# A change to a kernel

A Trainium2 kernel in raw Bass. Each change is traced through the code before it is run; then its result is given, and at the end why.

## The inputs

From the reference program:

~~~python
kernel_name = 'mk_decoder_preln_d4_seqx_r8_30cd80'
~~~

The reference program's inputs, by name, type and shape:

~~~text
x: float32 [8, 128, 256]
ctx_2048: float32 [8, 128, 256]
mask_BxS2_if1: int32 [8, 128]
mask_BxS2_bk0: bool [8, 128]
L0_attn_Wu: float32 [256, 256]
L0_attn_bu: float32 [256]
L0_attn_Wv: float32 [256, 256]
L0_attn_bv: float32 [256]
L0_attn_Wg1: float32 [64, 256]
L0_attn_bg1: float32 [64]
L0_attn_Wg2: float32 [256, 64]
L0_attn_bg2: float32 [256]
L0_attn_conv_w: float32 [256, 1, 3]
L0_attn_conv_b: float32 [256]
L0_xattn_w: float32 [256]
L0_xattn_u: float32 [256]
L0_ffn_router_w: float32 [32, 256]
L0_ffn_gate_w: float32 [32, 96, 256]
L0_ffn_up_w: float32 [32, 96, 256]
L0_ffn_down_w: float32 [32, 256, 96]
L1_attn_Wq: float32 [256, 256]
L1_attn_Wk: float32 [256, 64]
L1_attn_Wv: float32 [256, 64]
L1_attn_Wo: float32 [256, 256]
L1_xattn_wq: float32 [256, 2048]
L1_xattn_wk: float32 [256, 512]
L1_xattn_wv: float32 [256, 512]
L1_xattn_wo: float32 [2048, 256]
L1_xattn_wk_ctx: float32 [256, 512]
L1_xattn_wv_ctx: float32 [256, 512]
L1_xattn_q_norm_w: float32 [128]
L1_xattn_k_norm_w: float32 [128]
L1_ffn_gate_w: float32 [256, 8]
L1_ffn_gate_b: float32 [8]
L1_ffn_expert_w: float32 [8, 256, 256]
L1_ffn_expert_b: float32 [8, 256]
L2_attn_W_in: float32 [256, 1288]
L2_attn_conv_w: float32 [768, 4]
L2_attn_conv_b: float32 [768]
L2_attn_dt_bias: float32 [8]
L2_attn_A_log: float32 [8]
L2_attn_D_param: float32 [8]
L2_attn_norm_w: float32 [512]
L2_attn_W_out: float32 [512, 256]
L2_xattn_w_q: float32 [256, 256]
L2_xattn_w_k: float32 [64, 256]
L2_xattn_w_v: float32 [64, 256]
L2_xattn_w_o: float32 [256, 256]
L2_xattn_b_o: float32 [256]
L2_ffn_w_gate: float32 [1024, 256]
L2_ffn_w_up: float32 [1024, 256]
L2_ffn_w_down: float32 [256, 1024]
L3_attn_in_proj_w: float32 [2112, 256]
L3_attn_conv1d_weight: float32 [1536, 1, 4]
L3_attn_conv1d_bias: float32 [1536]
L3_attn_z_bias: float32 [512]
L3_attn_D: float32 [64]
L3_attn_out_proj_w: float32 [256, 512]
L3_ffn_Wr: float32 [16, 256]
L3_ffn_br: float32 [16]
L3_ffn_W1: float32 [1024, 256]
L3_ffn_W2: float32 [256, 1024]
~~~

## The kernel

This version passes the check below. Parts that the changes do not touch are left out, as marked.

~~~python
from contextlib import ExitStack
import numpy as np
import concourse.bass as bass
from concourse import mybir
P = 128
NB = 8
D = 256
N = NB * P
G = 512
BANKS = 8
NEG = -1e30
LOW, IMM = -3.0e38, -3.3e38
ALU = mybir.AluOpType
ACT = mybir.ActivationFunctionType
AX = mybir.AxisListType
F32 = mybir.dt.float32
BF16 = mybir.dt.bfloat16
CST = dict(ident=128, tri=128, strict=128, ones=128, causal=128, cos1=128, sin1=128,
           cosx=128, sinx=128, nf=512, first=128, blk=4)
VEC = dict(bu=2, bv=2, bg1=1, bg2=2, cw0=6, cb0=2, w=2, u=2, rw0=64, qn=1, kn=1, qns=1, kns=1,
           cw2=24, cb2=6, nw2=4, cw3=48, cb3=12, gate_b=8, dt_bias=8, A_log=8, D2=8, D3=64,
           br=16, z_bias=4, b_o=256, eps5=1, eps6=1, one=1, zero=1)
W_L0A = dict(WuT=512, WvT=512, g1T=128, g2T=256)
W_QUAD = dict(gate_up=4 * 384, down=3 * 256)
W_L1A = dict(q=512, qs=512, k=512, ks=512, v=128, o=512)
W_L1X = dict(q=4096, k=1024, v=1024, kc=1024, vc=1024, o=4096)
W_L1F = dict(gate=16, e=4096)
W_L2A = dict(inp=2 * 1288, out=1024)
W_L2X = dict(q=512, k=512, v=128, o=512)
W_L2F = dict(gate=2048, up=2048, down=2048)
W_L3A = dict(inp=2 * 2112, out=1024)
W_L3F = dict(r=32, w1=2048, w2=2048)
NE = 32
EI = 96
KV, XH = 4, 16
UNITS = NB * 8
ROUNDS = -(-UNITS // 3)
EXP_COLS = 640
QUADS = NE // 4
QUAD_COLS = sum(W_QUAD.values())
QUAD_SLOTS = 4
CHUNKS = 3 * QUADS
L1F_NORM = 21
SUMS_AT = 14
ARENA_A = 5632
ARENA_B = 12288
V_WINDOWS = sum(W_L1A.values())
def offsets(sizes):
    at, out = 0, {}
    for name, n in sizes.items():
        out[name] = (at, at + n)
        at += n
    return out, at
def plans():
    ln = [("ln", g, c) for g in range(2) for c in range(2)]
    out = [("o", bp) for bp in range(4)]
    p = {}
    guv = [[(k, rc, g) for g in range(2) for k in ("gate", "u", "v")] for rc in range(2)]
    p["l0a"] = ln + [("h", g) for g in range(2)] + guv[0] + [("ctx", g, c) for g in range(2) for c in range(2)] + guv[1] + out
    l = list(ln)
    for b in range(NB + 2):
        if b < NB:
            l += [("kc", b), ("vc", b)]
        if b >= 2:
            l += [("kt", b - 2)]
    p["l0x"] = l + out
    l = list(ln) + [("r",), ("rt",)] + [("acc", bp) for bp in range(4)]
    for m in range(CHUNKS):
        l += [(k, m, g) for g in range(2) for k in ("gate", "up")]
        l += [("wt",)] if m == 0 else []
        l += [("wr", q, g) for q in range(QUADS) if m == max(0, 3 * q - 1) for g in range(2)]
    p["l0f"] = l
    first = [[("k", g), ("q", 0, g), ("q", 1, g)] for g in range(2)]
# ... lines 74 to 81 stand in the diff
            l += [("k", w)] if r == 0 else []
            l += [("k2", w)] if r == sums_of_keys_at(w) else []
            l += [("q", w, hh) for hh in queries_at(w, r)]
            l += [("rq", w)] if r == 2 else []
            l += [("v", w // 4, i) for i in values_at(w, r)]
        if 1 <= t < 33:
            l += [("t", t - 1, 0), ("t", t - 1, 1)]
        if 2 <= t < 34:
            l += [("pv", t - 2)]
        if 3 <= t:
            l += [("o", t - 3)]
        if w < 8 and r == 2:
            l += [("rt", w)]
    p["l1x"] = l
    p["l1f"] = ln + [("r",), ("rt",)] + [("e", e, bp) for g in range(2) for e in range(8) for bp in (2 * g, 2 * g + 1)]
    l = ln[:2] + [("c", cc, 0) for cc in range(3)] + ln[2:] + [("c", 3, 0), ("dt",), ("c", 4, 0), ("c", 5, 0)] + \
        [("c", 0, 1), ("c", 1, 1), ("rt",)] + [("c", cc, 1) for cc in range(2, 6)] + \
        [("z", b) for b in range(NB)] + [("x", b) for b in range(NB)]
    for b in range(NB + 4):
        if b < NB:
            l += [("seg", b, 0), ("seg", b, 1), ("cb", b)]
        if 3 <= b < NB + 3:
            l += [("yt", b - 3)]
        if 1 <= b <= NB:
            l += [("y", b - 1)]
        if b >= 4:
            l += [("o", b - 4)]
    p["l2a"] = l
    p["l2x"] = ln + [(k, c, g) for c in range(2) for g in range(2) for k in ("q", "k")] + [("v",), ("mask", 0), ("mask", 1)] + heads_plan(SUMS_AT)
    l = [("qt", g, c) for g in range(2) for c in range(2)] + \
        [(k, b, h) for b in range(NB) for h in range(2) for k in ("gate", "up")]
    for b in range(NB + 1):
        if b < NB:
            l += [("ht", b)]
        if b >= 1:
            l += [("o", b - 1)]
    p["l2f"] = l
    l = ln + [("dt",)]
    for g in range(2):
        l += [("c", cc, g) for cc in range(12)] + [("z", 4 * g + i) for i in range(4)] + [("ea", g)] + \
            [("eb", g, 0), ("eb", g, 1)] + [("x", 4 * g + i) for i in range(4)]
        for t in range(20):
            if t < 16:
                if t % 4 == 0:
                    l += [("cb", g, t // 4, 0), ("cb", g, t // 4, 1)]
                l += [("seg", g, 2 * t), ("seg", g, 2 * t + 1)]
            if t % 2 and 3 <= t < 19:
                l += [("ya", g, (t - 3) // 2), ("yb", g, (t - 3) // 2)]
            if t >= 7 and (t - 7) % 4 == 0:
                l += [("o", 4 * g + (t - 7) // 4)]
    p["l3a"] = l
    p["l3x"] = ln + [("val",), ("s", 0), ("s", 1), ("t", 0), ("t", 1)] + out
    l = ln[:2] + [("h",) + mg for mg in hidden_order()[:2]] + ln[2:] + [("r",), ("rt",)]
    for k in range(2, 16 + 4):
        l += [("h",) + hidden_order()[k]] if k < 16 else []
        l += [("mt",)] if k == 5 else []
        l += [("m",) + mg for mg in masks_at(k)]
    p["l3f"] = l + out
    return p
def heads_plan(sums_at=None):
    l = []
    for r in range(ROUNDS + 5):
        l += [("s", u) for u in round_of(r)]
        if r == sums_at:
            l += [("ws",)]
        l += [("pv", x) for x in range(UNITS // 4) if (4 * x + 3) // 3 + 2 == r]
        l += [("t", u) for u in round_of(r - 1)]
        l += [("o", bp) for bp in range(4) if (16 * bp + 15) // 3 + 4 == r]
    return l
def round_of(r):
    return range(3 * r, min(3 * r + 3, UNITS)) if r >= 0 else ()
def l0f_down(m):
    if m <= CHUNKS - 2:
        return [(m - 1, (0, 1, 2, 3))] if m else []
# ... lines 156 to 161 stand in the diff
    return ((), (), (0, 1), (2, 3))[r] if w == 0 else (r,) if w == 4 else ()
def sums_of_keys_at(w):
    return 2 if w == 0 else 1
def hidden_order():
    return [(0, 0), (1, 0), (0, 1), (1, 1)] + [(m, g) for m in range(2, 8) for g in range(2)]
def masks_at(k):
    return hidden_order()[{6: slice(0, 2), 7: slice(2, 4)}.get(k, slice(k - 4, k - 3) if k >= 8 else slice(0, 0))]
def banks(plan):
    job_of, bank_of, use_of, uses, turn = {}, [], [], [0] * BANKS, 0
    for layer, keys in plan.items():
        kept = []
        for key in keys:
            job_of[(layer,) + key] = len(bank_of)
            while turn % BANKS in kept:
                turn += 1
            kept += [turn % BANKS] if key[0] == "acc" else []
            bank_of.append(turn % BANKS)
            turn += 1
            use_of.append(uses[bank_of[-1]])
            uses[bank_of[-1]] += 1
    return job_of, bank_of, use_of
def build(nc, a, out):
    plan = plans()
    job_of, bank_of, use_of = banks(plan)
    with ExitStack() as ctx:
        def sb(name, cols, dt=F32):
            return ctx.enter_context(nc.sbuf_tensor(name, [P, cols], dt))
        def sem(name):
            return ctx.enter_context(nc.semaphore(name))
        cst_at, ncst = offsets(CST)
        vec_at, nvec = offsets(VEC)
        cst_t, vec_t = sb("cst", ncst), sb("vec", nvec)
        X = sb("X", NB * D)
        XN = sb("XN", NB * D)
        XT = sb("XT", 2 * N)
        C = sb("C", NB * D)
        CT = sb("CT", 2 * N)
        WA, WB = sb("WA", ARENA_A), sb("WB", ARENA_B)
        identb, causalb, onesb = sb("identb", P, BF16), sb("causalb", 4 * P, BF16), sb("onesb", P, BF16)
        small = sb("small", 848)
        WORK = 18432
        work = sb("work", WORK)
        PS = ctx.enter_context(nc.psum_tensor("PS", [P, BANKS * G], F32))
        def cst(name, p0=0, p1=P):
            return cst_t[p0:p1, slice(*cst_at[name])]
        def vec(name, i=None, n=1, p0=0, p1=P):
            lo, hi = vec_at[name]
            return vec_t[p0:p1, lo:hi] if i is None else vec_t[p0:p1, lo + i:lo + i + n]
        mk1 = ctx.enter_context(nc.sbuf_tensor("mk1", [1, N], mybir.dt.int32))
        mk0 = ctx.enter_context(nc.sbuf_tensor("mk0", [1, N // 4], mybir.dt.int32))
        pad1 = ctx.enter_context(nc.sbuf_tensor("pad1", [P, N], BF16))
        pad0 = ctx.enter_context(nc.sbuf_tensor("pad0", [P, N], BF16))
        valid = ctx.enter_context(nc.sbuf_tensor("valid", [1, NB], F32))
        bank_full = [sem(f"bank_full{i}") for i in range(BANKS)]
        bank_free = [sem(f"bank_free{i}") for i in range(BANKS)]
        cst_in, x_in, ctx_in = sem("cst_in"), [sem(f"x_in{g}") for g in range(2)], sem("ctx_in")
        ident_in, vec_in, pick_ready = sem("ident_in"), sem("vec_in"), sem("pick_ready")
        windows_zero = sem("windows_zero")
        expert_b, eb_in = WB[:, 8192:8192 + 8 * D], sem("eb_in")
        wa_in, wb_in = sem("wa_in"), sem("wb_in")
        exp_in = [sem(f"exp_in{i}") for i in range(QUAD_SLOTS)]
        down_done, side_by_side = sem("down_done"), sem("side_by_side")
        y_out = sem("y_out")
        ctx_w_in, kc_in, vc_in = sem("ctx_w_in"), [sem(f"kc_in{i}") for i in range(2)], [sem(f"vc_in{g}") for g in range(2)]
# ... lines 226 to 229 left out
        class Handoff:
            def __init__(self, name):
                self.sem, self.given, self.taken = sem(name), 0, 0
            def give(self):
                self.given += 1
# ... lines 235 to 240 left out
        dve_to_pool, pool_to_dve, pool_own = Handoff("dve_to_pool"), Handoff("pool_to_dve"), sem("pool_own")
        tables_ready, queries_out = sem("tables_ready"), Handoff("queries_out")
        halves_ready, steps_ready, rates_ready = sem("halves_ready"), sem("steps_ready"), sem("rates_ready")
        half_steps, turned, head_squares, head_roots = Handoff("half_steps"), Handoff("turned"), Handoff("head_squares"), Handoff("head_roots")
        to_turn, key_normed, key_rooted = Handoff("to_turn"), Handoff("key_normed"), Handoff("key_rooted")
# ... lines 246 to 251 left out
        def stepper(name):
            own, latest = Handoff(name), []
            def step(to=own):
                if isinstance(to, int):
                    latest[:] = [bank_free[bank_of[to]], use_of[to] + 1]
                else:
                    to.give()
                    latest[:] = [to.sem, to.given]
# ... lines 260 to 275 left out
        sm = lambda lo, n: small[:, lo:lo + n]
# ... lines 277 to 281 left out
        def wk(lo, n, p0=0, p1=P):
            return work[p0:p1, lo:lo + n]
# ... lines 284 to 347 left out
        def l1x_q(w, hh):
            return wk((w % 2) * 2048 + hh * G, G)
# ... lines 350 to 361 left out
        def _(sp):
# ... lines 363 to 398 left out
            def context_keys(w):
# ... lines 400 to 402 left out
                sp.dma_start(l1x_k(w, 0), k_park[4 * g:4 * g + 4, :, kv * P:(kv + 1) * P].rearrange("b d t -> d b t")).then_inc(kc_in[w % 2], 16)
# ... lines 404 to 424 left out
        def _(pool):
# ... lines 426 to 442 left out
            pool.wait_ge(pool_to_dve.sem, pool_to_dve.given)
# ... lines 444 to 450 left out
            pairs = cst("ident").rearrange("p (a b) -> p a b", b=2)
            for k in range(2):
                nc.gpsimd.tensor_copy(r3(exchange, 2)[:, :, k], pairs[:, :, 1 - k]).then_inc(tables_ready, 1)
            pool.wait_ge(tables_ready, 2)
            for c in range(2):
                one = cst("ident", 0, 64)[:, 32 * c:32 * c + 32].rearrange("p (a d) -> p a d", d=8)
                for k in range(4):
                    nc.gpsimd.tensor_copy(spread[c].rearrange("p (a k d) -> p a k d", k=4, d=8)[:, :, k, :], one).then_inc(tables_ready, 1)
            roots()
            for b in range(NB):
                pool.wait_ge(key_squares.sem, key_squares.next())
                nc.gpsimd.tensor_scalar(sm(320 + 4 * b, 4), sm(288 + 4 * b, 4), 1.0 / P, 1e-6, ALU.mult, ALU.add).then_inc(pool_own, 1)
                pool_steps[0] += 1
                pool.wait_ge(pool_own, pool_steps[0])
                nc.gpsimd.tensor_tensor(sm(352 + 4 * b, 4), sm(320 + 4 * b, 4), sm(112, 4), ALU.pow).then_inc(key_roots.sem, key_roots.give())
            roots()
            for q in range(QUADS):
                pool.wait_ge(exp_in[q % QUAD_SLOTS], 80 * (q // QUAD_SLOTS + 1))
                if q >= 2:
                    pool.wait_ge(*full(job_of["l0f", "up", 3 * q - 4, 1]))
                nc.gpsimd.tensor_copy(quad_cols(q).rearrange("p (k e u) -> p k e u", e=4, u=32),
                                      quad(q, "gate_up").rearrange("p (e k u) -> p k e u", e=4, u=32)).then_inc(side_by_side, 1)
            pool.wait_ge(wa_in, 32)
            for k, n in enumerate(("k", "ks")):
                for c in range(2):
                    nc.gpsimd.tensor_copy(r3(keys_beside[:, c * P + k * 64:c * P + k * 64 + 64], 8),
                                          W(WA, W_L1A, n, c * D, (c + 1) * D).rearrange("p (a r d) -> p a r d", r=4, d=8)[:, :, 0, :]).then_inc(tables_ready, 1)
            roots()
            roots()
            def turn(q, cos, sin):
                h = lambda ap, lo: ap[lo:lo + 64]
                t = r3(pool_rot, P)
                bc = lambda ap, lo, n: ap[lo:lo + n, :].unsqueeze(1).to_broadcast([n, 4, P])
                nc.gpsimd.tensor_tensor(h(t, 0), h(q, 64), bc(sin, 64, 64), ALU.mult).then_inc(pool_own, 1)
                nc.gpsimd.tensor_tensor(h(t, 64), h(q, 0), bc(sin, 0, 64), ALU.mult).then_inc(pool_own, 1)
                pool_steps[0] += 2
                pool.wait_ge(pool_own, pool_steps[0])
                nc.gpsimd.tensor_tensor(q, q, bc(cos, 0, P), ALU.mult).then_inc(pool_own, 1)
                pool_steps[0] += 1
                pool.wait_ge(pool_own, pool_steps[0])
                nc.gpsimd.tensor_tensor(q, q, t, ALU.add).then_inc(pool_own, 1)
                pool_steps[0] += 1
                pool.wait_ge(pool_own, pool_steps[0])
            pool.wait_ge(wb_in, 16)
            pool.wait_ge(key_rooted.sem, key_rooted.next())
            for w in range(8):
                kk = l1x_k(w, 1)
                for what in ("k", 0, 1, 2, 3):
                    if not turned_by_dve(w, what):
                        pool.wait_ge(to_turn.sem, to_turn.next())
                        if what == "k":
                            turn(kk, kcos, ksin)
                        else:
                            turn(r3(l1x_q(w, what), P), qcos, qsin)
                pool.wait_ge(key_rooted.sem, key_rooted.next())
                if w == 0:
                    pool.sem_inc(turned.sem, turned.give())
                else:
                    nc.gpsimd.tensor_tensor(kk, kk, r3(l1x_root, P), ALU.mult).then_inc(turned.sem, turned.give())
                lo = w % 4 * 16
                pool.wait_ge(head_squares.sem, head_squares.next())
                nc.gpsimd.tensor_scalar(sm(768 + lo, 16), sm(768 + lo, 16), P * 1e-6, None, ALU.add).then_inc(pool_own, 1)
# ... lines 513 to 518 stand in the diff
            nc.gpsimd.memset(both, 0.0).then_inc(windows_zero, 1)
            pool.wait_ge(windows_zero, 2)
            nc.gpsimd.tensor_copy(tri_halves[0:64, :], cst("tri", 0, 64)[:, 0:64]).then_inc(halves_ready, 1)
            pool.wait_ge(halves_ready, 1)
            nc.gpsimd.tensor_copy(tri_halves[64:128, :], cst("tri", 64, 128)[:, 64:128]).then_inc(halves_ready, 1)
            pool.wait_ge(halves_ready, 2)
            for b in range(NB):
                pool.wait_ge(gate_squares.sem, gate_squares.next())
                nc.gpsimd.tensor_scalar(sm(144 + b, 1), sm(144 + b, 1), 1.0 / 512, 1e-5, ALU.mult, ALU.add).then_inc(pool_own, 1)
                pool_steps[0] += 1
                pool.wait_ge(pool_own, pool_steps[0])
                nc.gpsimd.tensor_tensor(sm(152 + b, 1), sm(144 + b, 1), sm(112, 1), ALU.pow).then_inc(gate_roots.sem, gate_roots.give())
            roots()
            pool.wait_ge(weight_scales, 1)
            done = 0
            for i, n in enumerate(("gate", "up", "down")):
                w = W(WB, W_L2F, n)
                for step in range(3):
                    if done:
                        pool.wait_ge(weights_ready, done)
                    if step == 0:
                        ins = nc.gpsimd.tensor_scalar(w, w, sm(139 + i, 1), MAGIC, ALU.mult, ALU.add)
                    elif step == 1:
                        ins = nc.gpsimd.tensor_scalar(w, w, MAGIC - 1.0, MAGIC + 1.0, ALU.max, ALU.min)
                    else:
                        ins = nc.gpsimd.tensor_scalar(wq[:, i * 2048:(i + 1) * 2048], w, MAGIC, None, ALU.subtract)
                    ins.then_inc(weights_ready, 1)
                    done += 1
            def next_step(ins):
                ins.then_inc(pool_own, 1)
                pool_steps[0] += 1
                pool.wait_ge(pool_own, pool_steps[0])
            for g in range(2):
                pool.wait_ge(dve_to_pool.sem, dve_to_pool.next())
                var, rstd, t = r3(sm(64 + 8 * g, 8), 2)[:, :, 1], sm(88 + 4 * g, 4), sm(116 + 4 * g, 4)
                next_step(nc.gpsimd.tensor_scalar(t, var, 1e-5, None, ALU.add))
                nc.gpsimd.tensor_tensor(rstd, t, sm(112, 4), ALU.pow).then_inc(pool_to_dve.sem, pool_to_dve.give())
                pool.wait_ge(pool_to_dve.sem, pool_to_dve.given)
                next_step(nc.gpsimd.tensor_tensor(t, var, rstd, ALU.mult))
                next_step(nc.gpsimd.tensor_tensor(t, t, rstd, ALU.mult))
                next_step(nc.gpsimd.tensor_scalar(t, t, 1e-6, None, ALU.add))
                nc.gpsimd.tensor_tensor(sm(152 + 4 * g, 4), t, sm(112, 4), ALU.pow).then_inc(rms_to_dve.sem, rms_to_dve.give())
            for g in range(2):
                t = sm(116 + 4 * g, 4)
                pool.wait_ge(squares_to_pool.sem, squares_to_pool.next())
                next_step(nc.gpsimd.tensor_scalar(t, sm(144 + 4 * g, 4), 1.0 / 1024, 1e-6, ALU.mult, ALU.add))
                nc.gpsimd.tensor_tensor(sm(152 + 4 * g, 4), t, sm(112, 4), ALU.pow).then_inc(rms_to_dve.sem, rms_to_dve.give())
            roots()
            pool.wait_ge(halves_ready, 2)
            pool.wait_ge(steps_ready, 1)
            pool.wait_ge(*full(job_of["l3a", "ln", 1, 1]))
            for half in range(2):
                lo, other = 64 * half, 64 - 64 * half
                nc.gpsimd.tensor_copy(dt_exchanged[lo:lo + 64, :], wk(14336, 512, other, other + 64)).then_inc(halves_ready, 1)
                pool.wait_ge(halves_ready, 3 + half)
            for i in range(4):
                nc.gpsimd.memset(l3a_x(i), 0.0).then_inc(windows_zero, 1)
            for g in range(2):
                if g:
                    pool.wait_ge(*full(job_of["l3a", "yb", 0, 7]))
                for i in range(4):
                    lo = 14336 + (4 * g + i) * 64
# ... lines 581 to 591 left out
        def _(pe):
# ... lines 593 to 765 left out
            for m in range(CHUNKS + 1):
                if m < CHUNKS:
                    q, part = m // 3, m % 3
                    if part == 0:
                        pe.wait_ge(side_by_side, q + 1)
                    for g in range(2):
                        for i, n in enumerate(("gate", "up")):
                            o = begin("l0f", n, m, g)
                            end(from_xt(o, P, g, lambda c: quad_cols(q)[:, ((2 * i + c) * 3 + part) * P:((2 * i + c) * 3 + part + 1) * P]))
                    if m == 0:
                        o = begin("l0f", "wt").bitcast(BF16)
                        pe.wait_ge(dve_to_pe.sem, dve_to_pe.next())
                        for b in range(NB):
                            ins = nc.tensor.transpose(o[0:96, b * P:(b + 1) * P], r3(parts, 96)[:, b, :], identb[:, :])
                        end(ins)
                    for qq in range(QUADS):
                        if m == max(0, 3 * qq - 1):
                            for g in range(2):
                                o = begin("l0f", "wr", qq, g)
                                pe.wait_ge(*freed(J("l0f", "wt")))
                                pe.wait_ge(pick_ready, 3)
                                end(mm(o, pick[:, qq * P:(qq + 1) * P], parts_t[:, g * G:(g + 1) * G], True, True))
                for x, pairs in l0f_down(m):
                    if pairs[0] == 0:
                        pe.wait_ge(dve_to_pe.sem, dve_to_pe.next())
                    for bp in pairs:
                        o = begin("l0f", "acc", bp) if x == 0 else bank(J("l0f", "acc", bp))
                        for i in range(2):
                            b = 2 * bp + i
                            ins = nc.tensor.matmul(o[:, i * D:(i + 1) * D], l0f_h(x)[:, b * P:(b + 1) * P],
                                                   quad(x // 3, "down")[:, x % 3 * D:(x % 3 + 1) * D],
                                                   start=x == 0 and i == 0, stop=x == CHUNKS - 1, skip_group_check=True)
                        if x == CHUNKS - 1:
                            end(ins, "l0f", "acc", bp)
                    if x < CHUNKS - 1 and pairs[-1] == 3:
                        ins.then_inc(down_done, 1)
            ln("l1a", (0,))
            pe.wait_ge(wa_in, 32)
            w1 = lambda n, *k, **kw: W(WA, W_L1A, n, *k, **kw)
            pe.wait_ge(tables_ready, 14)
            def projections(g):
                need_xt("l1a", g)
                o = begin("l1a", "k", g)
                end(from_xt(o, P, g, lambda cc: keys_beside[:, cc * P:(cc + 1) * P]))
                for c in range(2):
                    o = begin("l1a", "q", c, g)
                    end(from_xt(o, P, g, lambda cc: w1("q", cc * D + c * P, cc * D + c * P + P)))
            def exchanged_and_spread(g):
                for c in range(2):
                    pe.wait_ge(queries_out.sem, queries_out.next())
                    o = begin("l1a", "qs", c, g)
                    end(mm(o, exchange, l1a_q(c, g), True, True))
                    if c == 0:
                        pe.wait_ge(dve_to_pe.sem, dve_to_pe.next())
                    o = begin("l1a", "kr", c, g)
                    end(mm(o, spread[c], l1a_k(g), True, True))
            projections(0)
            ln("l1a", (1,))
            exchanged_and_spread(0)
            projections(1)
            values("l1a", w1("v"), XT)
            pe.wait_ge(dve_to_pe.sem, dve_to_pe.next())
            exchanged_and_spread(1)
            pe.wait_ge(act_to_pe.sem, act_to_pe.next())
            heads("l1a", w1("o"), None)
# ... lines 831 to 848 stand in the diff
                    if kv == 0 and r == 0:
                        need_xt("l1x", g)
                    if r == 0:
                        o = begin("l1x", "k", w)
                        end(from_xt(o, P, g, lambda c: wx("k", c * G + kv * P, c * G + kv * P + P)))
                    if r == sums_of_keys_at(w):
                        o = begin("l1x", "k2", w)
                        pe.wait_ge(*freed(J("l1x", "k", w)))
                        end(mm(o, cst("ones"), l1x_sq(0), True, True))
                    for hh in queries_at(w, r):
                        o = begin("l1x", "q", w, hh)
                        h = 4 * kv + hh
                        end(from_xt(o, P, g, lambda c: wx("q", c * 2048 + h * P, c * 2048 + h * P + P)))
                    if r == 2:
                        o = begin("l1x", "rq", w)
                        for h in range(4):
                            pe.wait_ge(*freed(J("l1x", "q", w, h)))
                        for h in range(4):
                            ins = mm(o[32 * h:32 * h + 32, :], cst("ones")[:, 0:32], l1x_sq(1 + h), True, True)
                        end(ins)
                    for i in values_at(w, r):
                        b = 4 * g + i
                        o = begin("l1x", "v", g, i)
                        for c in range(2):
                            ins = mm(o, xt(c, b * P, (b + 1) * P), wx("v", c * G, c * G + G), c == 0, c == 1)
                        end(ins)
                if 1 <= t < 33:
                    x = t - 1
                    pe.wait_ge(dve_to_pe.sem, dve_to_pe.next())
                    for kc in range(2):
                        o = begin("l1x", "t", x, kc)
                        for j in range(4):
                            ins = nc.tensor.transpose(o[:, j * P:(j + 1) * P],
                                                      l1x_p(x)[:, j * D + kc * P:j * D + (kc + 1) * P], cst("ident"))
                        end(ins)
                if 2 <= t < 34:
                    x = t - 2
                    g, kv, b = x // 16, x // 4 % 4, x % 4
                    o = begin("l1x", "pv", x)
                    if kv == 0:
                        pe.wait_ge(*freed(J("l1x", "v", g, b)))
                        pe.wait_ge(vc_in[g], 64)
                    for kc in range(2):
                        pe.wait_ge(*freed(J("l1x", "t", x, kc)))
                        ins = mm(o, l1x_v(g, b, kc)[:, kv * P:(kv + 1) * P], l1x_pt(x)[:, kc * G:(kc + 1) * G], kc == 0, kc == 1)
                    end(ins)
                if 3 <= t:
                    x = t - 3
                    o = begin("l1x", "o", x)
                    pe.wait_ge(*freed(J("l1x", "pv", x)))
                    for hh in range(4):
                        h = 4 * (x // 4 % 4) + hh
                        ins = mm(o[:, 0:D], C[:, (x % 3) * G + hh * P:(x % 3) * G + (hh + 1) * P],
                                 wx("o", h * D, h * D + D), hh == 0, hh == 3)
                    end(ins)
                if w < 8 and r == 2:
                    o = begin("l1x", "rt", w)
                    pe.wait_ge(*freed(J("l1x", "rq", w)))
                    for b in range(4):
                        ins = nc.tensor.transpose(o[:, b * P:(b + 1) * P], head_sums[:, b * P:(b + 1) * P], cst("ident"))
                    end(ins)
            ln("l1f")
# ... lines 911 to 1050 left out
            for g in range(2):
# ... lines 1052 to 1073 left out
                more = lambda o, l, r, e: nc.tensor.matmul(o, l, r, start=False, stop=e, skip_group_check=True)
                for t in range(20):
# ... lines 1076 to 1090 left out
                    if t % 2 and 3 <= t < 19:
# ... lines 1092 to 1097 left out
                        for k in range(2):
                            skip = wk(i * G + (c2 + k) * P, P)
                            for o, lo in ((ya, 0), (yb, 64)):
                                nc.tensor.matmul(o[:, k * 64:(k + 1) * 64], skip, cst("ident")[:, lo:lo + 64],
                                                 start=k == 0, stop=False, skip_group_check=True)
# ... lines 1103 to 1191 left out
        def _(act):
# ... lines 1193 to 1204 left out
            def normalise(g):
                act.wait_ge(dve_to_act.sem, dve_to_act.next())
                for b in (4 * g + 1, 4 * g + 3):
                    f(XN[:, b * D:(b + 1) * D], X[:, b * D:(b + 1) * D], ACT.Identity,
                      bias=sm(80 + b, 1), scale=sm(88 + b, 1)).then_inc(*act_step(act_to_pe))
# ... lines 1210 to 1215 left out
            for g in range(2):
                j = J("l0a", "h", g)
                act.wait_ge(*full(j))
                f(wk(g * G, G, 0, 64), bank(j, 64), ACT.Relu, bias=vec("bg1", 0, p1=64)).then_inc(*act_step(j))
            for rc in range(2):
                if rc == 1:
                    evac("l0a", "ctx", CT, (0, 1))
                for g in range(2):
                    j = J("l0a", "gate", rc, g)
                    act.wait_ge(*full(j))
                    f(wk(1024 + rc * N + g * G, G), bank(j), ACT.Sigmoid, bias=vec("bg2", rc)).then_inc(*act_step(act_to_dve))
# ... lines 1227 to 1232 left out
            for c in range(2):
# ... lines 1234 to 1236 left out
                f(e, kp, ACT.Exp, bias=sm(134 + c, 1)).then_inc(*act_step(act_to_dve))
            evicted = [0]
            def evict_to(j, scale=None):
# ... lines 1240 to 1244 left out
                if scale is None:
                    f(ctx_out(n), bank(j), ACT.Copy).then_inc(*act_step(j))
                else:
                    f(ctx_out(n), bank(j), ACT.Copy, scale=scale).then_inc(*act_step(j))
                act.wait_ge(*act_last())
                act.sem_inc(to_park.sem, to_park.give())
            for b in range(NB + 2):
# ... lines 1252 to 1259 left out
                if 1 <= b <= NB:
# ... lines 1261 to 1263 left out
                    for kv in range(KV):
                        f(ctx_keys(x)[:, kv * P:(kv + 1) * P], bank(j)[:, kv * P:(kv + 1) * P], ACT.Copy,
                          scale=sm(352 + 4 * x + kv, 1)).then_inc(*act_step(*([scaled_keys] if kv == KV - 1 else [])))
# ... lines 1267 to 1284 left out
                    f(parts_t, bank(j, 96).bitcast(BF16), ACT.Copy).then_inc(*act_step(j))
                for q in range(QUADS):
                    if m == max(0, 3 * q - 1):
                        for g in range(2):
                            j = J("l0f", "wr", q, g)
                            act.wait_ge(*full(j))
                            if q >= 2 and g == 0:
                                act.wait_ge(dve_to_act.sem, dve_to_act.next())
                            f(l0f_w(q)[:, g * G:(g + 1) * G], bank(j), ACT.Copy).then_inc(*act_step(j))
            def values(layer):
                j = J(layer, "v")
                act.wait_ge(windows_zero, 1 if layer == "l1a" else 2)
                act.wait_ge(*full(j))
                f(ones_window[:, 24:32], cst("ones")[:, 0:8], ACT.Copy).then_inc(*act_step())
                act.wait_ge(*act_last())
                f(r3(v_windows[:, 24:24 + 2048], 32)[:, :, 0:8], r3(bank(j), 8), ACT.Copy).then_inc(*act_step(act_to_pe))
                act.wait_ge(*act_last())
                act.sem_inc(bank_free[bank_of[j]], 1)
            def block_keys(layer, c, g, src, *to):
                for i in range(4):
                    f(wk((4 * c + i) * N + g * G, G), src, ACT.Copy, scale=cst("blk")[:, i:i + 1]).then_inc(*act_step(*(to if i == 3 else ())))
            def heads(layer):
                for key in heads_plan():
                    u, j = key[1], J(layer, *key)
                    if layer == "l2x" and key[0] == "s" and key[1] in (20, 26, 32):
                        i = (key[1] - 20) // 6
                        act.wait_ge(wb_in, 48)
                        if i:
                            act.wait_ge(weight_sums, i)
                        f(WB[:, 9216:9216 + 2048], W(WB, W_L2F, ("gate", "up", "down")[i]), ACT.Abs, accum_out=sm(128 + i, 1)).then_inc(weight_sums, 1)
                    if key[0] == "s":
                        act.wait_ge(dve_to_act.sem, dve_to_act.next())
                        if u >= 8:
                            act.wait_ge(*full(J(layer, "t", u - 8)))
                        for h in range(4):
                            f(wk(12288 + (u % 8) * G + h * P, P), bank(j)[:, h * P:(h + 1) * P], ACT.Exp,
                              bias=sm(704 + (u % 8) * 4 + h, 1)).then_inc(*act_step(*([j] if h == 3 else [])))
                    elif key[0] == "t" and u % 2 == 0:
                        act.wait_ge(*full(j))
                        if u >= 8:
                            act.wait_ge(*full(J(layer, "pv", (u - 8) // 4)))
                        f(wk(8192 + (u % 8) * G, G), bank(j), ACT.Copy).then_inc(*act_step(j))
            def queries_to_sbuf(g):
                for c in range(2):
                    j = J("l1a", "q", c, g)
                    act.wait_ge(*full(j))
                    f(l1a_q(c, g), bank(j), ACT.Copy).then_inc(*act_step(queries_out))
            def spread_keys(g):
                for c in range(2):
                    j = J("l1a", "kr", c, g)
                    act.wait_ge(*full(j))
                    block_keys("l1a", c, g, bank(j), j)
            normalise(0)
            evac("l1a", "ln", XT, (0,), (0,))
            normalise(1)
            queries_to_sbuf(0)
            evac("l1a", "ln", XT, (0,), (1,))
            spread_keys(0)
            queries_to_sbuf(1)
            values("l1a")
            spread_keys(1)
            act.wait_ge(*act_last())
# ... lines 1347 to 1354 stand in the diff
                        act.wait_ge(dve_to_act.sem, dve_to_act.next())
                        if s_ == 0 and t >= 2:
                            act.wait_ge(*full(J("l1x", "t", t - 2, 1)))
# ... lines 1358 to 1364 stand in the diff
                if w < 8:
                    if r == 0:
                        j = J("l1x", "k", w)
                        act.wait_ge(*full(j))
                        if w >= 1:
                            act.wait_ge(*full(J("l1x", "k2", w - 1)))
                        if w >= 2:
                            act.wait_ge(*full(J("l1x", "s", 4 * w - 5, 1)))
                        f(l1x_k(w, 1), r3(bank(j), P), ACT.Copy).then_inc(*act_step())
                        f(l1x_sq(0), bank(j), ACT.Square).then_inc(*act_step(act_to_dve if turned_by_dve(w, "k") else to_turn))
                        act.wait_ge(*act_last())
                        act.sem_inc(bank_free[bank_of[j]], 1)
                    if r == sums_of_keys_at(w):
                        j = J("l1x", "k2", w)
                        act.wait_ge(*full(j))
                        f(l1x_root, bank(j), ACT.Sqrt, bias=vec("eps6"), scale=1.0 / P).then_inc(*act_step(key_normed))
                        act.wait_ge(*act_last())
                        act.sem_inc(bank_free[bank_of[j]], 1)
                    for hh in queries_at(w, r):
                        j = J("l1x", "q", w, hh)
                        act.wait_ge(*full(j))
                        if w >= 1:
                            act.wait_ge(*full(J("l1x", "rt", w - 1) if hh == 0 else J("l1x", "rq", w - 1)))
                        f(l1x_q(w, hh), bank(j), ACT.Copy).then_inc(*act_step())
                        f(l1x_sq(1 + hh), bank(j), ACT.Square).then_inc(*act_step(act_to_dve if turned_by_dve(w, hh) else to_turn))
                        act.wait_ge(*act_last())
                        act.sem_inc(bank_free[bank_of[j]], 1)
                    if r == 2:
                        j = J("l1x", "rq", w)
                        act.wait_ge(*full(j))
                        f(head_sums, bank(j), ACT.Copy).then_inc(*act_step(j))
                    for i in values_at(w, r):
                        j = J("l1x", "v", w // 4, i)
                        act.wait_ge(*full(j))
                        f(l1x_v(w // 4, i, 1), bank(j), ACT.Copy).then_inc(*act_step(j))
                if 1 <= t < 33:
                    x = t - 1
                    j = J("l1x", "t", x, 1)
                    act.wait_ge(*full(j))
                    if x >= 2:
                        act.wait_ge(*full(J("l1x", "pv", x - 2)))
                    f(l1x_pt(x)[:, G:2 * G], bank(j), ACT.Copy).then_inc(*act_step(j))
                if 2 <= t:
                    x = t - 2
                    j = J("l1x", "pv", x)
                    act.wait_ge(*full(j))
                    if x >= 3:
                        act.wait_ge(*full(J("l1x", "o", x - 3)))
                    f(C[:, (x % 3) * G:(x % 3 + 1) * G], bank(j), ACT.Copy).then_inc(*act_step(j))
                if w < 8 and r == 2:
                    j = J("l1x", "rt", w)
                    act.wait_ge(*full(j))
                    f(r3(sm(768 + (w % 4) * 16, 16), 4), bank(j).rearrange("p (b h k) -> p b h k", h=4, k=32)[:, :, :, 0], ACT.Copy).then_inc(*act_step(head_squares))
                    act.wait_ge(*act_last())
                    act.sem_inc(bank_free[bank_of[j]], 1)
            ln("l1f")
            evac_logits("l1f", "r")
            for n in range(32):
                e, bp = n // 2 % 8, n // 16 * 2 + n % 2
                t = wk((n % 4) * G, G)
                act.wait_ge(dve_to_act.sem, dve_to_act.next())
                for i in range(2):
                    f(t[:, i * D:(i + 1) * D], t[:, i * D:(i + 1) * D], ACT.Relu,
                      scale=wk(5376, 64)[:, (2 * bp + i) * 8 + e:(2 * bp + i) * 8 + e + 1]).then_inc(*act_step(*([act_to_dve] if i else [])))
# ... lines 1429 to 1432 left out
            def own_tap(j, dst, tap, bias):
                act.wait_ge(*full(j))
                f(dst, bank(j), ACT.Identity, scale=tap, bias=bias).then_inc(*act_step(act_to_dve))
            def softplus(lo, n, rates=None):
# ... lines 1437 to 1439 left out
                f(wk(lo + n, n), wk(lo + n, n), ACT.Exp, scale=-1.0).then_inc(*act_step())
# ... lines 1441 to 1443 left out
                f(wk(lo + n, n), wk(lo + n, n), ACT.Ln, bias=vec("one")).then_inc(*act_step(act_to_dve))
# ... lines 1445 to 1485 left out
            for c in range(2):
                for g in range(2):
                    j = J("l2x", "q", c, g)
                    act.wait_ge(*full(j))
                    f(XN[:, c * N + g * G:c * N + (g + 1) * G], bank(j), ACT.Copy, scale=float(8 ** -0.5)).then_inc(*act_step(j))
# ... lines 1491 to 1505 left out
            for b in range(NB):
                for h in range(2):
# ... lines 1508 to 1513 left out
                    f(wk(10240 + h * G, G), bank(j), ACT.Silu, scale=sm(184 + b, 1)).then_inc(*act_step(act_to_dve))
# ... lines 1515 to 1527 left out
            for g in range(2):
# ... lines 1529 to 1535 left out
                for cc in range(4):
                    j = J("l3a", "z", 4 * g + cc)
                    act.wait_ge(*full(j))
                    f(wk(8192 + cc * G, G), bank(j), ACT.Silu, bias=vec("z_bias", cc)).then_inc(*act_step(j))
# ... lines 1540 to 1567 left out
            for g in range(2):
                act.wait_ge(dve_to_act.sem, dve_to_act.next())
                f(wk(g * G, G), wk(g * G, G), ACT.Exp, scale=1.0 / 16).then_inc(*act_step(act_to_dve))
# ... lines 1571 to 1593 left out
        def _(dve):
# ... lines 1595 to 1743 left out
            def softmax_top(j, n, k, wt, bias=None):
# ... lines 1745 to 1858 left out
            for g in range(2):
# ... lines 1860 to 1869 left out
                for c in range(2):
                    scale = float(8 ** -0.5)
# ... lines 1872 to 1874 left out
                    v.scalar_tensor_tensor(r3(t, P), r3(bank(j), P), scale, tb(cst("sin1")), ALU.mult, ALU.mult).then_inc(*dve_step(j))
                    j = J("l1a", "q", c, g)
                    v.scalar_tensor_tensor(r3(dst, P), r3(bank(j), P), scale, tb(cst("cos1")), ALU.mult, ALU.mult).then_inc(*dve_step(j))
# ... lines 1878 to 1899 left out
            def first_turn(r):
                kk = l1x_k(0, 1)
                if r == 0:
                    dve.wait_ge(act_to_dve.sem, act_to_dve.next())
                    rotate(kk, kcos, ksin)
                    for hh in range(2):
                        dve.wait_ge(act_to_dve.sem, act_to_dve.next())
                        rotate(r3(l1x_q(0, hh), P), qcos, qsin)
# ... lines 1908 to 1914 left out
            for t in range(-3, 36):
# ... lines 1916 to 1926 left out
                if 0 <= t < 32:
                    for s_ in range(2):
                        j = J("l1x", "s", t, s_)
                        dve.wait_ge(*full(j))
                        v.tensor_reduce(sm(base + 2 * s_, 2), r3(bank(j), D), AX.X, ALU.max).then_inc(*dve_step())
                        dve.wait_ge(*dve_last())
                        if t % 4 == 0 and s_ == 0:
                            dve.wait_ge(head_roots.sem, head_roots.next())
                        v.scalar_tensor_tensor(sm(base + 4 + 2 * s_, 2), sm(base + 2 * s_, 2), -1.0,
                                               sm(640 + (t // 4 % 4) * 16 + (t % 4) * 4 + s_ * 2, 2), ALU.mult, ALU.mult).then_inc(*dve_step(dve_to_act))
# ... lines 1937 to 2367 left out
~~~

## The check

Each version is built for the chip and then run in the instruction-level simulator with its race detector on. The run must end, and the outputs must be finite and agree with the reference within bounds. A version can fail by a data race, a semaphore race, a deadlock, NaN or inf, wrong values, a read of memory that it has not written, or a refusal by the build. The simulator fills memory that was never written with NaN and refuses most reads of bytes that still belong to an earlier tile. The race detector takes semaphore waits and drains, with what follows from them, as order. Queue order serves between TensorE's matmuls and transposes, except in the row-tile case below; on another engine it does not order a compute instruction's write after an earlier compute instruction's read, whatever the distance. It also counts as data races, when nothing orders them, two engines on one PSUM bank and 32-partition quadrant, reads included; two matmuls from different row tiles of one tiling mode into one bank and quadrant; and two Pool instructions in which different Q7 cores both read or both write the same 16 partitions, the cores being counted from each operand's start partition. A wait on an engine's compute instruction covers its earlier compute instructions. Most reads of SBUF or PSUM bytes last written under another tensor's name are refused, padding included.

## Change 1, to the kernel above

~~~diff
--- before.py
+++ after.py
@@ -74,8 +74,8 @@
     then = [[("qs", 0, g), ("kr", 0, g), ("qs", 1, g), ("kr", 1, g)] for g in range(2)]
     p["l1a"] = ln[:2] + first[0] + ln[2:] + then[0] + first[1] + [("v",)] + then[1] + heads_plan()
     l = list(ln)
-    for t in range(-4, 35):
-        w, r = t // 4 + 1, t % 4
+    for t in range(-5, 35):
+        w, r = projected_at(t)
         if 0 <= t < 32:
             l += [("s", t, 0), ("s", t, 1)]
         if w < 8:
@@ -156,6 +156,8 @@
     if m == CHUNKS - 1:
         return [(m - 1, (0, 1))]
     return [(m - 1, (0, 1)), (m - 2, (2, 3)), (m - 1, (2, 3))]
+def projected_at(t):
+    return (t + 5) // 4, (t + 5) % 4
 def queries_at(w, r):
     return ((2, 3), (0, 1), (), ())[r] if w == 0 else ((0, 1), (2, 3), (), ())[r]
 def values_at(w, r):
@@ -513,6 +515,7 @@
                 pool_steps[0] += 1
                 pool.wait_ge(pool_own, pool_steps[0])
                 nc.gpsimd.tensor_tensor(sm(640 + lo, 16), sm(768 + lo, 16), head_power, ALU.pow).then_inc(head_roots.sem, head_roots.give())
+                pool.wait_ge(head_roots.sem, head_roots.given)
             roots()
             roots()
             pool.wait_ge(*full(job_of["l2a", "z", NB - 1]))
@@ -831,18 +834,18 @@
             ln("l1x")
             pe.wait_ge(wb_in, 16)
             wx = lambda n, *k, **kw: W(WB, W_L1X, n, *k, **kw)
-            for t in range(-4, 35):
-                w, r = t // 4 + 1, t % 4
+            for t in range(-5, 35):
+                w, r = projected_at(t)
                 if 0 <= t < 32:
-                    if r == 0:
+                    if t % 4 == 0:
                         pe.wait_ge(turned.sem, turned.next())
-                        pe.wait_ge(kc_in[(w - 1) % 2], 16 * ((w - 1) // 2 + 1))
+                        pe.wait_ge(kc_in[t // 4 % 2], 16 * (t // 8 + 1))
                     for s_ in range(2):
                         o = begin("l1x", "s", t, s_)
                         mm(r3(o, D)[:, :, P:D], identb[:, :], r3(causalb[:, 0:2 * P], P), True, True)
                         for i in range(2):
-                            ins = nc.tensor.matmul(o[:, i * D:(i + 1) * D], l1x_q(t // 4, 2 * s_ + i)[:, r * P:(r + 1) * P],
-                                                   wk(8192 + (t // 4 % 2) * 1024 + r * D, D), start=False, stop=True, skip_group_check=True)
+                            ins = nc.tensor.matmul(o[:, i * D:(i + 1) * D], l1x_q(t // 4, 2 * s_ + i)[:, t % 4 * P:(t % 4 + 1) * P],
+                                                   wk(8192 + (t // 4 % 2) * 1024 + t % 4 * D, D), start=False, stop=True, skip_group_check=True)
                         end(ins)
                 if w < 8:
                     g, kv = w // 4, w % 4
@@ -1347,8 +1350,8 @@
             act.sem_inc(act_to_pe.sem, act_to_pe.give())
             heads("l1a")
             ln("l1x")
-            for t in range(-4, 34):
-                w, r = t // 4 + 1, t % 4
+            for t in range(-5, 34):
+                w, r = projected_at(t)
                 if 0 <= t < 32:
                     for s_ in range(2):
                         j = J("l1x", "s", t, s_)
@@ -1358,7 +1361,7 @@
                         for i in range(2):
                             q = 2 * s_ + i
                             f(l1x_p(t)[:, q * D:(q + 1) * D], bank(j)[:, i * D:(i + 1) * D], ACT.Exp,
-                              bias=sm(704 + (t % 4) * 16 + 4 + q, 1), scale=sm(640 + (t // 4 % 4) * 16 + r * 4 + q, 1),
+                              bias=sm(704 + (t % 4) * 16 + 4 + q, 1), scale=sm(640 + (t // 4 % 4) * 16 + t % 4 * 4 + q, 1),
                               accum_out=sm(704 + (t % 4) * 16 + 8 + q, 1)).then_inc(*act_step(*([act_to_dve] if i == 1 else [])))
                         act.wait_ge(*act_last())
                         act.sem_inc(bank_free[bank_of[j]], 1)
~~~

### Trace

1. Hunks in order.
 - `plans()`: l1x loop starts at t=-5 and takes `w, r` from `projected_at(t)`. This reorders the bank jobs of k, k2, q, rq, v, rt.
 - New `projected_at`: ((t+5)//4, (t+5)%4).
 - Pool: one added wait on `head_roots.sem` after the pow.
 - PE: same loop change. The `turned`/`kc_in` waits are keyed on `t % 4` and `t // 4`, and the query and key slices on `t % 4`.
 - ACT: same loop change, and the exp scale index `r*4` becomes `t % 4 * 4`.

2. Trips. The old projection of w stood at t=4w-4+r; the new one stands at t=4w-5+r, one step earlier. First: t=-5 gives (0,0). Middle: t=11 gives (4,0). Last step with `w < 8`: t=26 gives (7,3); at t=27, w=8 and every projection is skipped. Tails are unchanged: PE `o` at t=34 is x=31, ACT `pv` at t=33 is x=31.

3. Replaced indices. Old r was t%4, so `t % 4 * P`, `t % 4 * D` and `t % 4 * 4` keep their values. Old w-1 was t//4, and (t//4)//2 = t//8, so the `kc_in` wait is the same: at t=12, bank 1, value 16*(1+1)=32, as before. No printed use of `r` for scores remains.

4. Does PE begin jobs in plan order? Plan per step: s, s, k, k2, q, rq, v, t, t, pv, o, rt. PE has the same sequence under the same guards, with the same `projected_at`. The bank map is rebuilt from the plan, so numbering agrees.

5. Query slots, `(w % 2) * 2048`. Writing q(w) on ACT must follow the score reads of w-2, the last being s(4w-5). At t=4w-5 PE issues both s jobs before `begin("l1x", "q", w, hh)`. The Trainium skill states that matmuls start and complete in program order, so `act.wait_ge(*full(j))` on q covers s(4w-5). There is no slack step left, but the order stands. Pool's turning of q(w-2) ended before `turned`(w-2), which PE awaited at t=4w-8.

6. Key slots. `if w >= 2: act.wait_ge(*full(J("l1x", "s", 4 * w - 5, 1)))` stands before the write. That job now sits in the same PE step, ahead of k(w), so the wait can be met. For w=1 (t=-1) slot 1 has no earlier l1x reader.

7. Square buffers. `l1x_sq(0)` for k(w) waits full k2(w-1): t=4w-8, or t=-3 for w-1=0, against k(1) at t=-1. `l1x_sq(1+hh)` waits rt or rq of w-1, both at t=4w-7, before q(w) at 4w-5. These are earlier PE jobs, so neither wait can block for ever.

8. `l1x_root` is single. ACT writes it by Sqrt with only `full(k2 w)` in front, while Pool reads it for w-1 in `nc.gpsimd.tensor_tensor(kk, kk, r3(l1x_root, P), ALU.mult)`. Does the move remove the order? Old k2(w) was at t=4w-3. New k2(w), r=1, is at t=4w-4, where t%4=0. In that step PE first executes `pe.wait_ge(turned.sem, turned.next())` for group w-1, then s, then k2(w). So k2(w) is still behind Pool's multiply, on which `turned` is incremented. For w=1, t=0 awaits turned(0), given after `key_rooted`; the DVE multiply in front of that is in lines left out. k2(0) at t=-3 has no earlier l1x reader. The buffer is guarded by a margin of one job group.

9. `head_sums`: the copy for w follows full rq(w), and rt(w-1) precedes that on PE. `sm(768+...)` and `sm(640+...)` have four slots. Pool writes slot w%4 after `head_squares` of w, given by ACT at t=4w-3, long after its exps of group w-4 (last t=4w-13). DVE's reads of that group precede those exps through `dve_to_act`.

10. Deadlock over `turned`. At t=4w' PE waits for Pool, which needs q(w',0..3) (t=4w'-5, 4w'-4) and the key root from k2(w') (t=4w'-4). All are issued before the wait. The extra jobs k, q, q of w'+1 at t=4w'-1 need rt(w') (t=4w'-3) and k2(w') (t=4w'-4), both past.

11. Banks. Step t=4w-5 holds s0,s1,k,q,q,t0,t1,pv,o after a six-job step. Eight back: k needs s0(t-1), q needs s1(t-1), t0 needs the previous t1, pv needs the previous o, and o needs s0(t). The composition and the preceding step are those of the old r=0 step, merely at t%4=3. What differs is which DVE extras fall there, and that PE's `turned` and `kc_in` waits, at `t % 4 == 0`, do not. `head_roots` at t%4=0 depends on rt at t=4w-3, now earlier. At the start, t=1: t0 needs s0(0) and rt needs k2(1), both freed by ACT at its t=0. No cycle appears.

12. w=0: order k, q2, q3, q0, q1, then k2, rq, v0, v1, rt, then v2, v3. `first_turn` takes k, q0, q1 from `act_to_dve`, whose gives keep that order ahead of exp(0).

13. `act_to_dve` for w≥1: a turn by DVE there would change order against the exps of t=4w-4, since DVE's loop is unchanged. `turned_by_dve` and some DVE lines are left out. The one printed DVE turning routine uses `l1x_k(0, 1)` and `l1x_q(0, hh)`, that is w=0 only. No fault is shown.

14. Values at w=4 move to t=11..14. Their readers start at pv(16), t=18, behind `freed(J("l1x", "v", g, b))`. Group 0's last pv, x=15, stands at t=17, after the write in both versions, so an overlap between groups would not be new to this shift. The layout is left out.

15. Added Pool wait: `head_roots.given` equals what Pool has given by then, and only Pool increments that semaphore. It is met once the pow completes, a stricter order that does not depend on later work of others.

16. Weighing: no printed line yields a fault. The riskiest access is the Sqrt into `l1x_root` one step earlier, closed by the `turned` wait heading the same PE step. The residual doubt is DVE's unseen turning lines, where a mismatch would be a data race. The forecast is a pass.

Verdict before the run: it passes the check (chance of passing: 83 in 100).

### Result

The version passed the check. It also gave the right result on a Trainium2 chip.

## Why change 1 passed

A near version failed with a data race:

~~~text
RaceCondition: Serialization hazard (Pool instruction with Q7 core 4 reading SBUF partitions 64-79 then Pool instruction with Q7 core 0 reading SBUF partitions 64-79): the earlier instruction is Pool instruction #79 and engine Pool is only synchronized with Pool instructions through #78 when the current instruction issues; two Q7 cores both reading, or both writing, the same 16 SBUF partitions at the same time can corrupt data and hang the Pool engine (seen on trn2 hardware). Make the Pool engine wait for the earlier instruction's completion before it issues the current one.
Earlier instruction:
[cut]
~~~

From that version to this one:

~~~diff
--- before.py
+++ after.py
@@ -516,4 +516,5 @@
                 pool.wait_ge(pool_own, pool_steps[0])
                 nc.gpsimd.tensor_tensor(sm(640 + lo, 16), sm(768 + lo, 16), head_power, ALU.pow).then_inc(head_roots.sem, head_roots.give())
+                pool.wait_ge(head_roots.sem, head_roots.given)
             roots()
             roots()
~~~

Moving projection a step earlier removes an order that Pool relied on. In `turn`, the first Pool operation reads `h(q, 64)`. Its cores are counted from partition 64, so core 0 reads 64-79. The last Pool instruction of each group is the `ALU.pow`, whose operands start at partition 0, so core 4 reads 64-79 there. That pow gives only `head_roots`, and no `pool_own` wait covers it.

With the loop `t // 4 + 1`, ACT handled k(w+1) at t=4w, after taking `dve_to_act` for s(4w). DVE gives that only after `head_roots.next()` at `t % 4 == 0`. So `to_turn` for k(w+1) implied that the pow of w was complete.

With `projected_at`, k(w+1) comes at t=4w-1, before the exps of t=4w, and `to_turn` proves nothing about the pow. Here `pool.wait_ge(head_roots.sem, head_roots.given)` supplies the order directly.

The near version differs by that line alone. Its message names core 4 then core 0 on 64-79, with Pool synchronized only through #78. Likely #79 is the pow and #78 the `tensor_scalar` awaited through `pool_own`. The rule comes from the check and the message. The Trainium skill adds that consecutive Pool instructions are not a barrier between Q7 cores.

The trace in hindsight. The forecast reached a pass without the real cause. Step 15 met the deciding line but called it only "a stricter order", without the pow and `h(q, 64)` pair that it separates. Step 16 named `l1x_root` as the riskiest access, and step 8's `turned` wait does guard that.

Step 11 is false where it says "Step t=4w-5 holds s0,s1,k,q,q,t0,t1,pv,o after a six-job step" for every w: t=11 also holds a v, ten jobs, and t=14, before t=15, has seven. For w=2, t=3 follows t=2, which has only five jobs because `o` begins at t=3, so k there reuses the bank of rt(1), not of s0(t-1), and the preceding step is not that of the old r=0 step. For w=1, t=-1 holds only k, q, q.

Step 10 puts k2(w') at t=4w'-4 for every w', but k2(0) stands at t=-3; that is still before the wait at t=0, so its conclusion holds.

Steps 8, 13 and 14 rested on lines left out: the DVE multiply and turns, and the value layout. The pass settles these for the simulator's detector, and the chip run gave right values.

To carry over. When work is moved earlier in a pipeline, check which Pool instructions were ordered only through another engine's later step, and whether a Pool operand starting at another partition now follows one without a completion wait.
